# Normalized linear attention, learned coupling cycles, gated feed-forward, final layer norm

A Trainium2 kernel in raw Bass, and a series of changes to it. Each change is traced through the code, then its result is given.

Eight batches of 512 tokens pass through layer norm, linear attention with exponential features, a small network that yields coupling factors for twelve slots (three cycles of four batch pairs), and a gated feed-forward in three chunks per batch. Each engine runs its own instruction queue; TensorE writes PSUM banks, ScalarE applies the table functions, VectorE and GpSimd do the elementwise work, and the sync queue moves data. Memory is reused heavily: `pq_flat` later backs `hid`, `sg`, `u2`, `un` and `yb`, and one bank of `bank67` holds half of `ps_num`, then `ps_z`, `ps_ax` and `ps_last[1]` in turn. Order between queues comes from counted semaphores, and `link` makes a queue wait for its own instruction.

## The inputs

The reference program's inputs, by name, type and shape:

~~~text
L0_attn_x: float32 [8, 512, 128]
L0_attn_Wqkv: float32 [128, 384]
L0_attn_bqkv: float32 [384]
L0_attn_Wg: float32 [128, 341]
L0_attn_bg: float32 [341]
L0_attn_Wu: float32 [128, 341]
L0_attn_bu: float32 [341]
L0_attn_Wd: float32 [341, 128]
L0_attn_bd: float32 [128]
L0_attn_g1: float32 [128]
L0_attn_b1: float32 [128]
L0_attn_g2: float32 [128]
L0_attn_b2: float32 [128]
L0_ffn_cn_w1: float32 [128, 128]
L0_ffn_cn_b1: float32 [128]
L0_ffn_cn_w2: float32 [128, 64]
L0_ffn_cn_b2: float32 [64]
L0_ffn_cn_w3: float32 [64, 32]
L0_ffn_cn_b3: float32 [32]
L0_ffn_cn_w4: float32 [32, 1]
L0_ffn_cn_b4: float32 [1]
L0_ffn_gc_w1: float32 [128, 64]
L0_ffn_gc_b1: float32 [64]
L0_ffn_gc_w2: float32 [64, 32]
L0_ffn_gc_b2: float32 [32]
L0_ffn_gc_w3: float32 [32, 1]
L0_ffn_gc_b3: float32 [1]
L0_ffn_adaptive_range: float32 [1]
~~~

## The kernel

This version passes the check below. Parts that the changes do not touch are left out, as marked.

~~~python
from contextlib import ExitStack
import concourse.bass as bass
from concourse import mybir
F32 = mybir.dt.float32
F32R = mybir.dt.float32r
BF16 = mybir.dt.bfloat16
ALU = mybir.AluOpType
ACT = mybir.ActivationFunctionType
P = 128
BATCHES, SEQ, D = 8, 512, 128
TILES = SEQ // P
NTILE = BATCHES * TILES
HID = 2 * 512 // 3
CHUNKS = -(-HID // P)
CHUNK_ROWS = [min(P, HID - c * P) for c in range(CHUNKS)]
ACT_NORMS = 5
PAIRS = BATCHES // 2
CYCLES = 3
HALVES = ((0, 1), (2, 3))
SLOTS = CYCLES * PAIRS
LN_EPS, ATTN_EPS = 1e-5, 1e-6
BASE_COUPLING, W_GLOBAL, W_TOKEN = 0.1, 0.7, 0.3
BLK = D // 4
COLS = ["bq", "bk", "bv", "bd", "cn_b1", "cn_b2", "cn_b3", "cn_b4", "range", "gc_b1", "gc_b2", "gc_b3", "g1", "b1"] + \
    [f"bg{c}" for c in range(CHUNKS)] + [f"bu{c}" for c in range(CHUNKS)]
COL = {name: i for i, name in enumerate(COLS)}
SMALL = {"cn_w2": 64, "cn_w3": 64, "cn_w4": 4, "gc_w1": 64, "gc_w2": 32, "gc_w3": P, "eye": P}
SMALL_AT = {n: sum(list(SMALL.values())[:i]) for i, n in enumerate(SMALL)}
def gated_block(nc, x, w_first, w_small, w_ffn, w_down, cols, rows, out):
    x_dram = x.rearrange("b (p t) d -> b p (t d)", t=TILES)
    out_dram = out.rearrange("b (p t) d -> b p (t d)", t=TILES)
    with ExitStack() as ctx:
        def sb(name, shape, dt=F32):
            return ctx.enter_context(nc.sbuf_tensor(name, shape, dt))
        def sem(name):
            return ctx.enter_context(nc.semaphore(name))
# ... lines 37 to 55 left out
        def sm(name, rows_=P):
            return small[0:rows_, SMALL_AT[name]:SMALL_AT[name] + SMALL[name]]
# ... lines 58 to 79 left out
        def in_pq(at, n):
            return pq_flat[:, at * SEQ:(at + n) * SEQ]
        hid = [in_pq(3 * i, 3).rearrange("p (c n) -> p c n", c=CHUNKS) for i in range(2)]
        sg = [in_pq(6 + i, 1) for i in range(2)]
        u2 = [in_pq(8 + i, 1).rearrange("p (t d) -> p t d", t=TILES) for i in range(2)]
        un = [in_pq(10 + i, 1).rearrange("p (t d) -> p t d", t=TILES) for i in range(2)]
        yb = [in_pq(12 + i, 1).rearrange("p (t d) -> p t d", t=TILES) for i in range(2)]
        st = [sb(f"st{i}", [P, BATCHES, TILES, 6]) for i in range(3)]
        mv = [sb(f"mv{i}", [P, BATCHES, TILES, 2]) for i in range(3)]
        nm = [sb(f"nm{i}", [P, BATCHES, TILES]) for i in range(3)]
        ve = [sb(f"ve{i}", [P, BATCHES, TILES]) for i in range(3)]
        rstd = [sb(f"rstd{i}", [P, BATCHES, TILES]) for i in range(3)]
        nmr = [sb(f"nmr{i}", [P, BATCHES, TILES]) for i in range(3)]
        den = sb("den", [P, BATCHES, TILES])
        rden = sb("rden", [P, BATCHES, TILES])
        sum_hi, sum_lo, ctx_sum = sb("sum_hi", [P, BATCHES]), sb("sum_lo", [P, BATCHES]), sb("ctx_sum", [P, BATCHES])
        gh1, gh2, gt = sb("gh1", [P, BATCHES]), sb("gh2", [P, BATCHES]), sb("gt", [P, BATCHES])
        base = sb("base", [P, BATCHES])
        tt = sb("tt", [P, SLOTS, 2, TILES])
        cpl = sb("cpl", [P, SLOTS, 2, TILES])
        ab = sb("ab", [P, PAIRS, 6, 2 * TILES])
        bank = [ctx.enter_context(nc.psum_tensor(f"bank{i}", [P, SEQ], F32)) for i in range(6)]
        bank67 = ctx.enter_context(nc.psum_tensor("bank67", [P, TILES, SEQ // 2], F32))
        ps_xT, ps_x1T, ps_q, ps_k, ps_kv, ps_num = bank[0], bank[0], bank[2], [bank[3], bank[4], bank[1]], bank[5], bank67
        ps_h1, ps_h2 = [bank[3], bank[4]], [bank[1], bank[2]]
        ps_h3 = bank[5][:, 0:SEQ // 2]
        ps_bias = bank[1][:, 0:SEQ // 2].bitcast(BF16)
        ps_gf = bank[2][:, 0:3 * BATCHES].rearrange("p (a b) -> p a b", a=3)
        ps_bf = bank[5][:, 440:440 + 2 * CHUNKS]
        ps_z = bank67[:, 0, 0:SLOTS * 8].rearrange("p (s n) -> p s n", s=SLOTS)
        ps_gate = [bank[0][:], bank67[:, 2:4].rearrange("p a n -> p (a n)")]
        ps_up, ps_down = [bank[3], bank[4]], [bank[1], bank[2]]
        ps_last = [bank[2], bank67[:, 0], bank[0], bank[3]]
        ps_un = bank[5][:].rearrange("p (t d) -> p t d", t=TILES)
        ps_ax = bank67[:, 0:2].rearrange("p a n -> p (a n)").rearrange("p (t d) -> p t d", t=TILES)
        x_loaded = [sem(f"x_loaded{b}") for b in range(BATCHES)]
        first_loaded, small_loaded, ffn_loaded = sem("first_loaded"), sem("small_loaded"), sem("ffn_loaded")
        down_loaded, cols_loaded, rows_loaded = sem("down_loaded"), sem("cols_loaded"), sem("rows_loaded")
        sign_ready, first_hi_ready, centred = sem("sign_ready"), sem("first_hi_ready"), sem("centred")
        first_ready, bias_ready, ffn_ready, bffn_ps, bffn_ready = [
            sem(n) for n in ("first_ready", "bias_ready", "ffn_ready", "bffn_ps", "bffn_ready")]
        ffn_step, pool_const, cols_ready, consts_ready = sem("ffn_step"), sem("pool_const"), sem("cols_ready"), sem("consts_ready")
        eye_ready, split_ready, bias_ps, rstd0_ready = [
            sem(n) for n in ("eye_ready", "split_ready", "bias_ps", "rstd0_ready")]
        dve_step, pool_step = sem("dve_step"), sem("pool_step")
        st_ready, mv_ready, mean_ready = [[sem(f"{n}{i}") for i in range(3)] for n in ("st_ready", "mv_ready", "mean_ready")]
        rstd_ready = [None, sem("rstd_ready1"), sem("rstd_ready2")]
        xn_ready, tx_ready = sem("xn_ready"), sem("tx_ready")
        xT_ps, xT_hi_ready, xT_lo_ready = sem("xT_ps"), sem("xT_hi_ready"), sem("xT_lo_ready")
        q_ps, eq_ready, qf_ready = sem("q_ps"), sem("eq_ready"), sem("qf_ready")
        k_ps, ek_ready, kf_ready, v_ready, pq_ready = [sem(n) for n in ("k_ps", "ek_ready", "kf_ready", "v_ready", "pq_ready")]
        kv_ps, kv_ready, num_ps, u1_ready = sem("kv_ps"), sem("kv_ready"), sem("num_ps"), sem("u1_ready")
        den_ready, rden_ready, x1n_ready, x1T_ps, x1_hi_ready, x1_lo_ready, x1g_ready = [
            sem(n) for n in ("den_ready", "rden_ready", "x1n_ready", "x1T_ps", "x1_hi_ready", "x1_lo_ready", "x1g_ready")]
        ctx_ready, gf_ps, gf_act, base_ready = sem("ctx_ready"), sem("gf_ps"), sem("gf_act"), sem("base_ready")
        h1_ps, h1_ready, h2_ps, h2_ready = sem("h1_ps"), sem("h1_ready"), sem("h2_ps"), sem("h2_ready")
        h3_ps, h3_ready, z_ps, tt_ready = sem("h3_ps"), sem("h3_ready"), sem("z_ps"), sem("tt_ready")
        r_ready, s_ready, cpl_ready, ab_ready, ax_ready, o_ready = [
            sem(n) for n in ("r_ready", "s_ready", "cpl_ready", "ab_ready", "ax_ready", "o_ready")]
        gate_ps, up_ps, sg_ready, hid_ready = sem("gate_ps"), sem("up_ps"), sem("sg_ready"), sem("hid_ready")
        down_ps, u2_ready, un_ready = sem("down_ps"), sem("u2_ready"), sem("un_ready")
        g_ready, mn_ready, y_ready = sem("g_ready"), sem("mn_ready"), sem("y_ready")
        y_stored = [sem("y_stored0"), sem("y_stored1")]
        block = ctx.enter_context(nc.Block())
        @block.sync
        def _(sp):
            sp.dma_start(x_tok[:, 0], x_dram[0]).then_inc(x_loaded[0], 16)
            sp.dma_start(col[:], cols).then_inc(cols_loaded, 16)
            sp.dma_start(small[:], w_small).then_inc(small_loaded, 16)
            sp.dma_start(first_raw[:], w_first).then_inc(first_loaded, 16)
            sp.dma_start(x_tok[:, 1], x_dram[1]).then_inc(x_loaded[1], 16)
            sp.dma_start(x_tok[:, 2], x_dram[2]).then_inc(x_loaded[2], 16)
            sp.dma_start(row[:], rows.to_broadcast([P, row.shape[1]])).then_inc(rows_loaded, 16)
            sp.dma_start(ffn_raw[:], w_ffn).then_inc(ffn_loaded, 16)
            sp.dma_start(wd[:], w_down).then_inc(down_loaded, 16)
            for b in range(3, BATCHES):
                sp.dma_start(x_tok[:, b], x_dram[b]).then_inc(x_loaded[b], 16)
            for b in range(BATCHES - 1):
                sp.wait_ge(y_ready, b + 1)
                sp.dma_start(out_dram[b], yb[b % 2]).then_inc(y_stored[b % 2], 16)
            b = BATCHES - 1
            for half, tiles in enumerate(HALVES):
                sp.wait_ge(y_ready, b + half + 1)
                sp.dma_start(out_dram[b][:, tiles[0] * D:(tiles[-1] + 1) * D],
                             u2[b % 2][:, tiles[0]:tiles[-1] + 1].rearrange("p t d -> p (t d)")).then_inc(y_stored[b % 2], 16)
            sp.wait_ge(y_stored[0], 16 * (BATCHES // 2))
            sp.wait_ge(y_stored[1], 16 * (BATCHES // 2 + 1))
        @block.gpsimd
        def _(pool):
            steps = [0]
            def link(ins):
                steps[0] += 1
                ins.then_inc(pool_step, 1)
                pool.wait_ge(pool_step, steps[0])
            def power(i, b, tiles=range(TILES), half=0):
                pool.wait_ge(mean_ready[i], b + half + 1)
                ts = slice(tiles[0], tiles[-1] + 1)
                link(pool.tensor_scalar(ve[i][:, b, ts], mv[i][:, b, ts, 1], 1.0, LN_EPS, ALU.mult, ALU.add))
                return pool.tensor_tensor(rstd[i][:, b, ts], ve[i][:, b, ts], minus_half[:, ts], ALU.pow)
            def norm_x(b):
                link(power(0, b))
                for t in range(TILES):
                    last = pool.tensor_scalar(xn_tok[:, b, t], x_tok[:, b, t], nm[0][:, b, t:t + 1],
                                              rstd[0][:, b, t:t + 1], ALU.add, ALU.mult)
                last.then_inc(xn_ready, 1)
            def rstd_of(i, b):
                link(power(i, b))
                pool.tensor_tensor(nmr[i][:, b], nm[i][:, b], rstd[i][:, b], ALU.mult).then_inc(rstd_ready[i], 1)
            def finish(b):
                pool.wait_ge(un_ready, b + 1)
                pool.wait_ge(y_ready, b)
                pool.wait_ge(y_stored[b % 2], 16 * (b // 2))
                link(pool.tensor_tensor(yb[b % 2], un[b % 2], tx_tok[:, b], ALU.mult))
                pool.tensor_tensor(yb[b % 2], yb[b % 2], x_tok[:, b], ALU.add).then_inc(y_ready, 1)
            def norm_x1(b):
                pool.wait_ge(rstd_ready[1], b + 1)
                pool.wait_ge(x1n_ready, b)
                pool.wait_ge(x1T_ps, b - 1)
                pool.wait_ge(x1g_ready, b - 1)
                for t in range(TILES):
                    last = pool.tensor_scalar(x1n[:, b % 2, t], u1[:, b % 2, t], nm[1][:, b, t:t + 1],
                                              rstd[1][:, b, t:t + 1], ALU.add, ALU.mult)
                last.then_inc(x1n_ready, 1)
            def scale_x1(b):
                pool.wait_ge(x1n_ready, b + 1)
                if b == 0:
                    pool.wait_ge(rows_loaded, 16)
                pool.tensor_tensor(x1g[:, b], x1n[:, b % 2], row_g1.unsqueeze(1).to_broadcast([P, TILES, D]),
                                   ALU.mult).then_inc(x1g_ready, 1)
            def twist_x(b):
                pool.wait_ge(xn_ready, b + 1)
                for to, frm, s in ((0, 2, 1.0), (1, 3, -1.0), (2, 0, -1.0), (3, 1, 1.0)):
                    last = pool.tensor_scalar(tx_tok[:, b, :, to * BLK:(to + 1) * BLK],
                                              xn_tok[:, b, :, frm * BLK:(frm + 1) * BLK], s, 0.0, ALU.mult, ALU.add)
                last.then_inc(tx_ready, 1)
            def s_pair(j):
                pool.wait_ge(r_ready, 2 * (j + 1))
                n0, n1 = 2 * TILES * j, 2 * TILES * (j + 1)
                c0 = cpl[:, j].rearrange("p a t -> p (a t)").unsqueeze(2).to_broadcast([P, 2 * TILES, D])
                link(pool.tensor_tensor(pq[:, n0:n1, 0], pq[:, n0:n1, 0], c0, ALU.mult))
                pool.tensor_tensor(pq[:, n0:n1, 1], pq[:, n0:n1, 1], pq[:, n0:n1, 0],
                                   ALU.subtract).then_inc(s_ready, 1)
            def scalars_2(j):
                pool.wait_ge(cpl_ready, PAIRS + j + 1)
                c0, c1 = [cpl[:, j + PAIRS * n].rearrange("p a t -> p (a t)") for n in range(2)]
                a1, b1, t0 = [ab[:, j, i] for i in (0, 1, 4)]
                link(pool.tensor_tensor(t0, c0, c1, ALU.mult))
                pool.tensor_scalar(a1, t0, -1.0, 1.0, ALU.mult, ALU.add)
                link(pool.tensor_tensor(b1, c0, c1, ALU.add))
            def scalars_3(j):
                pool.wait_ge(cpl_ready, 2 * PAIRS + j + 1)
                c2 = cpl[:, j + 2 * PAIRS].rearrange("p a t -> p (a t)")
                a1, b1, a, b, t0, t1 = [ab[:, j, i] for i in range(6)]
                pool.tensor_tensor(t1, c2, b1, ALU.mult)
                link(pool.tensor_tensor(t0, c2, a1, ALU.mult))
                pool.tensor_tensor(a, a1, t1, ALU.subtract)
                pool.tensor_tensor(b, b1, t0, ALU.add).then_inc(ab_ready, 1)
            def gate_rows(b):
                pool.wait_ge(g_ready, b + 1)
                pool.tensor_tensor(tx_tok[:, b], xn_tok[:, b], row_g2.unsqueeze(1).to_broadcast([P, TILES, D]),
                                   ALU.mult)
                link(pool.tensor_tensor(xn_tok[:, b], xn_tok[:, b],
                                        row_b2.unsqueeze(1).to_broadcast([P, TILES, D]), ALU.mult))
                pool.tensor_tensor(x_tok[:, b], x_tok[:, b], xn_tok[:, b], ALU.add).then_inc(mn_ready, 1)
            pool.memset(minus_half[:], -0.5).then_inc(pool_const, 1)
            pool.wait_ge(pool_const, 1)
# ... lines 246 to 258 left out
                    scale_x1(b - 3)
            for j in range(PAIRS):
                s_pair(j)
            for b in (BATCHES - 2, BATCHES - 1):
                scale_x1(b)
            for j in range(PAIRS):
                scalars_2(j)
            for j in range(PAIRS):
                scalars_3(j)
            for b in range(BATCHES):
                gate_rows(b)
                if b == BATCHES - 1:
                    pool.wait_ge(mn_ready, b)
                    finish(BATCHES - 3)
                if b >= 1:
                    rstd_of(2, b - 1)
            for half, tiles in enumerate(HALVES):
                power(2, BATCHES - 1, tiles, half).then_inc(rstd_ready[2], 1)
        @block.scalar
        def _(act):
            def hi_x(b):
                act.wait_ge(xT_ps, b + 1)
                if b >= 2:
                    act.wait_ge(k_ps, TILES * (b - 1))
                act.activation(xT_hi[:, b % 2], ps_xT[:], ACT.Identity,
                               accum_out=sum_hi[:, b:b + 1]).then_inc(xT_hi_ready, 1)
            def exp_q(b):
                act.wait_ge(q_ps, b + 1)
                if b >= 2:
                    act.wait_ge(qf_ready, b - 1)
                act.activation(eq[:, b % 2], ps_q[:], ACT.Exp, bias=minus_one[:, 0:1]).then_inc(eq_ready, 1)
            def token_tile(n):
                act.wait_ge(k_ps, n + 1)
                if n >= 3:
                    act.wait_ge(kf_ready, n - 2)
                act.activation(ek[:, n % 3], ps_k[n % 3][:, 0:D], ACT.Exp, bias=minus_one[:, 0:1]).then_inc(ek_ready, 1)
                if n >= 3:
                    act.wait_ge(kv_ps, n - 2)
                act.copy(v1[:, n % 3, 0:D], ps_k[n % 3][:, D:2 * D]).then_inc(v_ready, 1)
                act.copy(pq[:, n].rearrange("p a d -> p (a d)"), ps_k[n % 3][:, 2 * D:4 * D]).then_inc(pq_ready, 1)
# ... lines 299 to 308 left out
            def hi_x1(b):
                act.wait_ge(x1T_ps, b + 1)
                act.copy(x1_hi[:, b], ps_x1T[:]).then_inc(x1_hi_ready, 1)
            def global_act(i):
                act.wait_ge(gf_ps, i + 1)
                if i == 2:
                    act.activation(gt[:], ps_gf[:, 2], ACT.Tanh, scale=0.5, bias=half_gb3[:, 0:1]).then_inc(gf_act, 1)
                else:
                    m, dst, name = ((64, gh1, "gc_b1"), (32, gh2, "gc_b2"))[i]
                    act.activation(dst[0:m], ps_gf[0:m, i], ACT.Gelu, scale=1.0 / SEQ if i == 0 else 1.0,
                                   bias=col[0:m, COL[name]:COL[name] + 1]).then_inc(gf_act, 1)
            def gelu_1(s, pars=(0, 1)):
                for par in pars:
                    m = 2 * s + par
                    act.wait_ge(h1_ps, m + 1)
                    if s >= 2:
                        act.wait_ge(h2_ps, s - 1)
                    act.activation(h1[:, s % 2, par], ps_h1[par][:], ACT.Gelu,
                                   bias=col[:, COL["cn_b1"]:COL["cn_b1"] + 1]).then_inc(h1_ready, 1)
            def gelu_2(s):
                act.wait_ge(h2_ps, s + 1)
                if s >= 2:
                    act.wait_ge(h3_ps, s - 1)
                for ch in range(2):
                    cs = slice(ch * 256, (ch + 1) * 256)
                    act.activation(h2[:, s % 2, cs], ps_h2[s % 2][:, cs], ACT.Gelu,
                                   bias=col[:, COL["cn_b2"]:COL["cn_b2"] + 1]).then_inc(h2_ready, 1)
            def gelu_3(s):
                act.wait_ge(h3_ps, s + 1)
                if s >= 2:
                    act.wait_ge(z_ps, s - 1)
                act.activation(h3[:, s % 2], ps_h3, ACT.Gelu,
                               bias=col[:, COL["cn_b3"]:COL["cn_b3"] + 1]).then_inc(h3_ready, 1)
            def tanh_z(s):
                act.wait_ge(z_ps, s + 1)
                act.activation(tt[:, s].rearrange("p par (ch u) -> p u ch par", ch=2),
                               ps_z[:, s].rearrange("p (u ch par) -> p u ch par", u=2, ch=2), ACT.Tanh,
                               bias=half_b4[:, 0:1], scale=0.5).then_inc(tt_ready, 1)
            def scale_xn(b):
                act.wait_ge(ab_ready, b // 2 + 1)
                if b == 0:
                    act.wait_ge(tt_ready, SLOTS)
                else:
                    act.wait_ge(o_ready, b)
                for t in range(TILES):
                    i = TILES * (b % 2) + t
                    last = act.mul(ps_ax[:, t], xn_tok[:, b, t], ab[:, b // 2, 2, i:i + 1])
                last.then_inc(ax_ready, 1)
            def silu_o(b):
                act.wait_ge(o_ready, b + 1)
                act.activation(xn_tok[:, b], xn_tok[:, b], ACT.Silu).then_inc(g_ready, 1)
            def silu_gate(n):
                b, c = divmod(n, CHUNKS)
                act.wait_ge(gate_ps, n + 1)
                if n >= 2:
                    act.wait_ge(hid_ready, n - 1)
                if n == 0:
                    act.wait_ge(bffn_ready, 1)
                m = CHUNK_ROWS[c]
                act.activation(sg[n % 2][0:m], ps_gate[n % 2][0:m], ACT.Silu,
                               bias=bffn[0:m, c:c + 1]).then_inc(sg_ready, 1)
            def norm_2(b):
                act.wait_ge(rstd_ready[2], b + 1)
                if b == BATCHES - 3:
                    act.wait_ge(y_ready, b - 1)
                elif b >= 1:
                    act.wait_ge(y_ready, b if b < BATCHES - 3 else b - 1)
                for t in range(TILES):
                    last = act.activation(un[b % 2][:, t] if b == BATCHES - 3 else ps_un[:, t], u2[b % 2][:, t],
                                          ACT.Identity, scale=rstd[2][:, b, t:t + 1], bias=nmr[2][:, b, t:t + 1])
                last.then_inc(un_ready, 1)
            act.wait_ge(small_loaded, 16)
            act.copy(eye_bf[:], eye).then_inc(eye_ready, 1)
            act.wait_ge(consts_ready, 1)
            act.wait_ge(sign_ready, 1)
            act.copy(first_hi[:], first_raw[:]).then_inc(first_hi_ready, 1)
            hi_x(0)
            for b in range(BATCHES):
                exp_q(b)
# ... lines 388 to 400 left out
            global_act(2)
            for s in range(SLOTS - 2):
                gelu_2(s)
                if s in (0, 2, 4):
# ... lines 405 to 409 left out
                gelu_1(s + 2, (1,))
            gelu_2(SLOTS - 2)
            tanh_z(SLOTS - 3)
            gelu_2(SLOTS - 1)
            gelu_3(SLOTS - 2)
            tanh_z(SLOTS - 2)
            gelu_3(SLOTS - 1)
            tanh_z(SLOTS - 1)
            for b in range(BATCHES + 1):
                if b < BATCHES:
                    silu_gate(CHUNKS * b)
                    if b == 0:
                        scale_xn(0)
                    silu_gate(CHUNKS * b + 1)
                    if b + 1 < BATCHES:
                        scale_xn(b + 1)
                    silu_gate(CHUNKS * b + 2)
                if b == 0:
                    silu_o(0)
                if b >= 2:
                    norm_2(b - 2)
                if b + 1 < BATCHES:
                    silu_o(b + 1)
        @block.vector
        def _(dve):
            steps = [0]
            def mark(ins):
                steps[0] += 1
                ins.then_inc(dve_step, 1)
                return ins
            def link(ins):
                mark(ins)
                dve.wait_ge(dve_step, steps[0])
            def measure(i, b, src, tiles=range(TILES)):
                for t in tiles:
                    last = dve.bn_stats(st[i][:, b, t], src[:, t])
                last.then_inc(st_ready[i], 1)
            def moments(i, b, tiles=range(TILES), half=0):
                dve.wait_ge(st_ready[i], b + half + 1)
                for t in tiles:
                    last = dve.bn_aggr(mv[i][:, b, t], st[i][:, b, t])
                last.then_inc(mv_ready[i], 1)
            def negate_mean(i, b, tiles=range(TILES), half=0):
                dve.wait_ge(mv_ready[i], b + half + 1)
                ts = slice(tiles[0], tiles[-1] + 1)
                dve.tensor_scalar(nm[i][:, b, ts], mv[i][:, b, ts, 0], -1.0, None, ALU.mult).then_inc(mean_ready[i], 1)
            def stats(i, b, src):
                measure(i, b, src)
                moments(i, b)
                negate_mean(i, b)
            def stats_x(b):
                dve.wait_ge(x_loaded[b], 16)
                stats(0, b, x_tok[:, b])
            def norm_first(b):
                dve.wait_ge(rstd0_ready, 1)
                for t in range(TILES):
                    last = dve.tensor_scalar(xn_tok[:, b, t], x_tok[:, b, t], nm[0][:, b, t:t + 1],
                                             rstd[0][:, b, t:t + 1], ALU.add, ALU.mult)
                last.then_inc(xn_ready, 1)
            def lo_x(b):
                dve.wait_ge(xT_hi_ready, b + 1)
                if b >= 2:
                    dve.wait_ge(k_ps, TILES * (b - 1))
                dve.scalar_tensor_tensor(out=xT_lo[:, b % 2], in0=ps_xT[:], scalar=1.0,
                                         in1=xT_hi[:, b % 2].bitcast(F32), op0=ALU.mult, op1=ALU.subtract,
                                         accum_out=sum_lo[:, b:b + 1]).then_inc(xT_lo_ready, 1)
            def feature_q(b):
                dve.wait_ge(eq_ready, b + 1)
                if b >= 2:
                    dve.wait_ge(num_ps, b - 1)
                dve.scalar_tensor_tensor(out=qf[:, b % 2], in0=eq[:, b % 2], scalar=1.0, in1=ps_q[:],
                                         op0=ALU.min, op1=ALU.max).then_inc(qf_ready, 1)
            def feature_k(n):
                dve.wait_ge(pq_ready, n + 1)
                if n >= 3:
                    dve.wait_ge(kv_ps, n - 2)
                dve.scalar_tensor_tensor(out=kf[:, n % 3], in0=ek[:, n % 3], scalar=1.0, in1=ps_k[n % 3][:, 0:D],
                                         op0=ALU.min, op1=ALU.max).then_inc(kf_ready, 1)
            def copy_kv(b):
                dve.wait_ge(kv_ps, TILES * (b + 1))
                if b >= 2:
                    dve.wait_ge(num_ps, b - 1)
                dve.tensor_copy(kv_sb[:, b % 2], ps_kv[:, 0:D + 1]).then_inc(kv_ready, 1)
            def add_eps(b):
                dve.wait_ge(num_ps, b + 1)
                dve.tensor_scalar(den[:, b], ps_num[:, :, D], ATTN_EPS, None, ALU.add).then_inc(den_ready, 1)
            def invert_den(b):
                dve.wait_ge(den_ready, b + 1)
                dve.reciprocal(rden[:, b], den[:, b]).then_inc(rden_ready, 1)
            def attend(b):
                dve.wait_ge(rden_ready, b + 1)
                if b >= 2:
                    dve.wait_ge(x1n_ready, b - 1)
                for t in range(TILES):
                    last = dve.scalar_tensor_tensor(out=u1[:, b % 2, t], in0=ps_num[:, t, 0:D],
                                                    scalar=rden[:, b, t:t + 1], in1=xn_tok[:, b, t],
                                                    op0=ALU.mult, op1=ALU.add)
                last.then_inc(u1_ready, 1)
            def measure_u1(b):
                dve.wait_ge(u1_ready, b + 1)
                measure(1, b, u1[:, b % 2])
            def stats_u1(b):
                measure_u1(b)
                moments(1, b)
                negate_mean(1, b)
            def lo_x1(b):
                dve.wait_ge(x1_hi_ready, b + 1)
                dve.tensor_tensor(x1_lo[:, b], ps_x1T[:], x1_hi[:, b].bitcast(F32), ALU.subtract).then_inc(x1_lo_ready, 1)
            def coupling(s):
                j = s % PAIRS
                dve.wait_ge(tt_ready, s + 1)
                if s == 0:
                    dve.wait_ge(base_ready, 1)
                dve.scalar_tensor_tensor(out=cpl[:, s], in0=tt[:, s], scalar=gain[:, 1:2],
                                         in1=base[:, 2 * j:2 * j + 2].unsqueeze(2).to_broadcast([P, 2, TILES]),
                                         op0=ALU.mult, op1=ALU.add).then_inc(cpl_ready, 1)
            def next_r(s):
                cycle, j = divmod(s, PAIRS)
                dve.wait_ge(cpl_ready, s + 1)
                if cycle == 1:
                    dve.wait_ge(s_ready, j + 1)
                for i in range(2 * TILES):
                    n = 2 * TILES * j + i
                    ins = dve.scalar_tensor_tensor(out=r_tok[:, n], in0=pq[:, n, 1],
                                                    scalar=cpl[:, s, i // TILES, i % TILES:i % TILES + 1],
                                                    in1=pq[:, n, 0] if cycle == 0 else r_tok[:, n],
                                                    op0=ALU.mult, op1=ALU.add)
                    if i % TILES == TILES - 1:
                        ins.then_inc(r_ready, 1)
            def o3(b):
                j = b // 2
                dve.wait_ge(ax_ready, b + 1)
                for t in range(TILES):
                    i = TILES * (b % 2) + t
                    last = dve.scalar_tensor_tensor(out=xn_tok[:, b, t], in0=tx_tok[:, b, t],
                                                    scalar=ab[:, j, 3, i:i + 1], in1=ps_ax[:, t],
                                                    op0=ALU.mult, op1=ALU.add)
                last.then_inc(o_ready, 1)
            def hidden(n):
                b, c = divmod(n, CHUNKS)
                m = CHUNK_ROWS[c]
                dve.wait_ge(up_ps, n + 1)
                dve.wait_ge(sg_ready, n + 1)
                if b >= 2:
                    dve.wait_ge(down_ps, b - 1)
                dve.scalar_tensor_tensor(out=hid[b % 2][0:m, c], in0=ps_up[n % 2][0:m],
                                         scalar=bffn[0:m, CHUNKS + c:CHUNKS + c + 1], in1=sg[n % 2][0:m],
                                         op0=ALU.add, op1=ALU.mult).then_inc(hid_ready, 1)
            def residual_2(b):
                dve.wait_ge(down_ps, b + 1)
                dve.wait_ge(x1g_ready, b + 1)
                if b >= 2:
                    dve.wait_ge(un_ready, b - 1)
                dve.tensor_tensor(u2[b % 2], ps_down[b % 2][:].rearrange("p (t d) -> p t d", t=TILES), x1g[:, b],
                                  ALU.add).then_inc(u2_ready, 1)
                dve.wait_ge(u2_ready, b + 1)
                stats(2, b, u2[b % 2])
            def residual_last(half):
                b = BATCHES - 1
                dve.wait_ge(down_ps, BATCHES + half)
                if half == 0:
                    dve.wait_ge(x1g_ready, BATCHES)
                    dve.wait_ge(un_ready, b - 1)
                for t in HALVES[half]:
                    last = dve.tensor_tensor(u2[b % 2][:, t], ps_last[t][:, 0:D], x1g[:, b, t], ALU.add)
                last.then_inc(u2_ready, 1)
            def measure_last(half):
                dve.wait_ge(u2_ready, BATCHES + half)
                measure(2, BATCHES - 1, u2[(BATCHES - 1) % 2], HALVES[half])
            def finish(b):
                dve.wait_ge(un_ready, b + 1)
                dve.wait_ge(mn_ready, b + 1)
                if b >= 2:
                    dve.wait_ge(y_stored[b % 2], 16 * (b // 2))
                link(dve.tensor_tensor(ps_un, ps_un, tx_tok[:, b], ALU.mult))
                if b == BATCHES - 2:
                    dve.wait_ge(y_ready, b)
                dve.tensor_tensor(yb[b % 2], ps_un, x_tok[:, b], ALU.add).then_inc(y_ready, 1)
            def centre_last(half):
                b = BATCHES - 1
                dve.wait_ge(mean_ready[2], BATCHES + half)
                if half == 0:
                    dve.wait_ge(mn_ready, BATCHES)
                for t in HALVES[half]:
                    last = dve.scalar_tensor_tensor(out=u2[b % 2][:, t], in0=u2[b % 2][:, t],
                                                    scalar=nm[2][:, b, t:t + 1], in1=tx_tok[:, b, t],
                                                    op0=ALU.add, op1=ALU.mult)
                last.then_inc(centred, 1)
            def finish_last(half):
                b = BATCHES - 1
                dve.wait_ge(centred, half + 1)
                dve.wait_ge(rstd_ready[2], BATCHES + half)
                for t in HALVES[half]:
                    last = dve.scalar_tensor_tensor(out=u2[b % 2][:, t], in0=u2[b % 2][:, t],
                                                    scalar=rstd[2][:, b, t:t + 1], in1=x_tok[:, b, t],
                                                    op0=ALU.mult, op1=ALU.add)
                last.then_inc(y_ready, 1)
            def split_bias():
                dve.wait_ge(cols_loaded, 16)
                dve.tensor_scalar(bias_col[:, 0:2], col[:, 0:2], 1.0, None, ALU.add)
                dve.tensor_copy(bias_col[:, 2:3], col[:, 2:3])
                link(dve.tensor_tensor(bias_col[:, 3:4], col[:, 3:4], col[:, COL["b1"]:COL["b1"] + 1], ALU.add))
                for part in range(3):
                    last = dve.tensor_copy(bias_split[:, :, part], bias_col[:])
                    if part < 2:
                        link(last)
                        link(dve.tensor_tensor(bias_col[:], bias_col[:], bias_split[:, :, part], ALU.subtract))
                last.then_inc(split_ready, 1)
# ... lines 618 to 646 left out
            for b in range(BATCHES):
# ... lines 648 to 653 left out
                if b == BATCHES - 1:
                    dve.wait_ge(xT_lo_ready, BATCHES)
                    dve.tensor_tensor(ctx_sum[:], sum_hi[:], sum_lo[:], ALU.add).then_inc(ctx_ready, 1)
                if b >= 1:
                    copy_kv(b - 1)
# ... lines 659 to 700 left out
            for c, m in enumerate(CHUNK_ROWS):
                last = dve.tensor_tensor(bffn[0:m, c::CHUNKS], ps_bf[0:m, c::CHUNKS],
                                         col[0:m, COL["bg0"] + c::CHUNKS], ALU.add)
            last.then_inc(bffn_ready, 1)
            stats_u1(BATCHES - 1)
            lo_x1(BATCHES - 3)
            dve.wait_ge(gf_act, 3)
            dve.tensor_scalar(base[:], gt[:], gain[:, 0:1], BASE_COUPLING, ALU.mult, ALU.add).then_inc(base_ready, 1)
            for s in range(SLOTS):
                coupling(s)
                if s < 2 * PAIRS:
                    next_r(s)
                    if s in (1, 3):
                        lo_x1(BATCHES - 2 + s // 2)
            for b in range(BATCHES):
                hidden(CHUNKS * b)
                if b >= 3:
                    finish(b - 3)
                if b == 0:
                    o3(0)
                hidden(CHUNKS * b + 1)
                if b + 1 < BATCHES:
                    o3(b + 1)
                hidden(CHUNKS * b + 2)
                if b >= 1:
                    residual_2(b - 1)
            last = BATCHES - 1
            residual_last(0)
            measure_last(0)
# ... lines 730 to 741 left out
        def _(pe):
            def transposes(dst, src):
                for t in range(TILES):
                    last = pe.transpose(dst[:, t * P:(t + 1) * P], src[:, t], eye)
                return last
            def transpose_x(b):
                pe.wait_ge(xn_ready, b + 1)
                if b >= 1:
                    pe.wait_ge(xT_lo_ready, b)
                if b >= 5:
                    pe.wait_ge(x1_lo_ready, b - 4)
                transposes(ps_xT, xn_tok[:, b]).then_inc(xT_ps, 1)
            def project_q(b):
                pe.wait_ge(xT_hi_ready, b + 1)
# ... lines 756 to 777 left out
            def sum_kv(n):
                b, t = divmod(n, TILES)
                pe.wait_ge(kf_ready, n + 1)
                pe.wait_ge(v_ready, n + 1)
                if t == 0 and b >= 1:
                    pe.wait_ge(kv_ready, b)
                pe.matmul(ps_kv[:, 0:D + 1], kf[:, n % 3], v1[:, n % 3], start=(t == 0),
                          stop=(t == TILES - 1)).then_inc(kv_ps, 1)
# ... lines 786 to 794 left out
            def transpose_x1(b):
                pe.wait_ge(x1n_ready, b + 1)
                if b >= 1:
                    pe.wait_ge(x1_lo_ready, b)
                pe.wait_ge(xT_lo_ready, min(b + 5, BATCHES))
                transposes(ps_x1T, x1n[:, b % 2]).then_inc(x1T_ps, 1)
            def layer_1(s, pars=(0, 1)):
                cycle, j = divmod(s, PAIRS)
                for par in pars:
                    m = 2 * s + par
                    if cycle >= 1:
                        pe.wait_ge(r_ready, m - 2 * PAIRS + 1)
                    if m >= 2:
                        pe.wait_ge(h1_ready, m - 1)
# ... lines 809 to 811 left out
            def layer_2(s):
                pe.wait_ge(h1_ready, 2 * s + 2)
                if s >= 2:
                    pe.wait_ge(h2_ready, 2 * (s - 1))
                for par in range(2):
                    last = pe.matmul(ps_h2[s % 2][64 * par:64 * par + 64, :], sm("cn_w2"), h1[:, s % 2, par],
                                     start=True, stop=True)
                last.then_inc(h2_ps, 1)
# ... lines 820 to 829 left out
            def layer_4(s):
                pe.wait_ge(h3_ready, s + 1)
                if s == 0:
                    pe.wait_ge(u1_ready, BATCHES)
                else:
                    pe.wait_ge(tt_ready, s)
                for u in range(2):
                    last = pe.matmul(ps_z[:, s, 4 * u:4 * u + 4], h3[:, s % 2, u * P:(u + 1) * P], sm("cn_w4"),
                                     start=True, stop=True)
                last.then_inc(z_ps, 1)
            def global_layer(i):
                if i == 0:
                    pe.wait_ge(ctx_ready, 1)
                    pe.matmul(ps_gf[0:64, 0], sm("gc_w1"), ctx_sum[:], start=True, stop=True).then_inc(gf_ps, 1)
                else:
                    pe.wait_ge(gf_act, i)
                    k, m, src, w = ((64, 32, gh1, "gc_w2"), (32, P, gh2, "gc_w3"))[i - 1]
                    pe.matmul(ps_gf[0:m, i], sm(w, k), src[0:k], start=True, stop=True).then_inc(gf_ps, 1)
# ... lines 848 to 878 left out
                        last = pe.matmul(dst[:, t * P:(t + 1) * P], hid[b % 2][0:m, c, t * P:(t + 1) * P],
                                         wd[0:m, c], start=False, stop=(c == CHUNKS - 1))
                if tiles[-1] == TILES - 1:
                    last.then_inc(down_ps, 1)
            def down_last():
                b = BATCHES - 1
                for t in range(TILES):
                    if t == 0:
                        pe.wait_ge(u2_ready, b - 1)
                    if t == 1:
                        pe.wait_ge(o_ready, BATCHES)
                    if t == 2:
                        pe.wait_ge(hid_ready, CHUNKS * (b + 1) - 1)
                    pe.matmul(ps_last[t][:, 0:D], ones_bf[:, 0:P], bias3[:, 3 * D:4 * D], start=True, stop=False)
                    for c in range(CHUNKS - 1):
                        pe.wait_ge(hid_ready, CHUNKS * b + c + 1)
                        m = CHUNK_ROWS[c]
                        pe.matmul(ps_last[t][:, 0:D], hid[b % 2][0:m, c, t * P:(t + 1) * P], wd[0:m, c],
                                  start=False, stop=False)
                pe.wait_ge(hid_ready, CHUNKS * (b + 1))
                c = CHUNKS - 1
                m = CHUNK_ROWS[c]
                for tiles in HALVES:
                    for t in tiles:
                        last = pe.matmul(ps_last[t][:, 0:D], hid[b % 2][0:m, c, t * P:(t + 1) * P], wd[0:m, c],
                                         start=False, stop=True)
                    last.then_inc(down_ps, 1)
# ... lines 906 to 949 left out
            layer_2(SLOTS - 1)
            pe.wait_ge(h1_ready, 2 * SLOTS)
            pe.wait_ge(ffn_ready, 1)
            pe.wait_ge(x1_lo_ready, BATCHES)
# ... lines 954 to 959 left out
            gate_up(1)
            pe.wait_ge(h2_ready, 2 * SLOTS)
            pe.wait_ge(down_loaded, 16)
            for b in range(BATCHES):
# ... lines 964 to 969 left out
def kernel(**inputs):
# ... lines 971 to 977 left out
    def padded(v, rows, at=0):
        out = np.zeros((rows,) + v.shape[1:], f32)
        out[at:at + v.shape[0]] = v
        return out
# ... lines 982 to 994 left out
    cols = [w["cn_b1"], np.tile(w["cn_b2"], 2), np.tile(w["cn_b3"], 4), np.repeat(w["cn_b4"], P),
# ... lines 996 to 1005 left out
    for name, v in sent.items():
        v = np.ascontiguousarray(v)
        arrays[f"in_{name}"] = v
        args.append(nc.dram_tensor(f"in_{name}", v.shape, mybir.dt.from_np(v.dtype), kind="ExternalInput").ap())
    out = nc.dram_tensor("out", sent["x"].shape, F32, kind="ExternalOutput").ap()
# ... lines 1011 to 1014 left out
~~~

## The check

Each version is built for the chip and then run in the instruction-level simulator with its race detector on. The run must end, and the outputs must be finite and agree with the reference within bounds. A version can fail by a data race (a PSUM bank conflict among them), a semaphore race, a deadlock, NaN or inf, wrong values, a read of memory that it has not written, or a refusal by the build. The simulator fills memory that was never written with NaN and refuses most reads of bytes that still belong to an earlier tile.

## Change 1, to the kernel above

~~~diff
--- before.py
+++ after.py
@@ -581,10 +581,10 @@
                 dve.wait_ge(mn_ready, b + 1)
                 if b >= 2:
                     dve.wait_ge(y_stored[b % 2], 16 * (b // 2))
-                link(dve.tensor_tensor(ps_un, ps_un, tx_tok[:, b], ALU.mult))
                 if b == BATCHES - 2:
                     dve.wait_ge(y_ready, b)
-                dve.tensor_tensor(yb[b % 2], ps_un, x_tok[:, b], ALU.add).then_inc(y_ready, 1)
+                link(dve.tensor_tensor(yb[b % 2], un[b % 2], tx_tok[:, b], ALU.mult))
+                dve.tensor_tensor(yb[b % 2], yb[b % 2], x_tok[:, b], ALU.add).then_inc(y_ready, 1)
             def centre_last(half):
                 b = BATCHES - 1
                 dve.wait_ge(mean_ready[2], BATCHES + half)
~~~

The change makes the vector engine's `finish` multiply `un[b % 2]` into `yb[b % 2]` and add there, instead of working in `ps_un`, after all its waits. Two things are to be checked: whether `norm_2` writes `un[b % 2]` for every batch that this `finish` handles, and whether `yb[b % 2]` is free of its earlier store when the multiply writes it.

On VectorE the batch loop calls `finish(b - 3)`, which covers batches 0 to 4, and the test `b == BATCHES - 2` serves batch 6; GpSimd calls `finish(BATCHES - 3)` for batch 5. `norm_2` picks its output by `un[b % 2][:, t] if b == BATCHES - 3 else ps_un[:, t]`. Batch 5 therefore lands in `un[1]`, while batches 0 to 4 and 6 land in `ps_un`, which is `bank[5]`. `dve.wait_ge(un_ready, b + 1)` orders the multiply after `norm_2(b)`, but for these six batches `norm_2(b)` wrote the other buffer. The multiply reads what that 512-column slice of `pq_flat` held before.

`yb[b % 2]` leaves by a DMA that adds 16 to `y_stored[b % 2]`. Batch `b` has `b // 2` earlier batches of its parity, and `dve.wait_ge(y_stored[b % 2], 16 * (b // 2))` stands ahead of the multiply, 48 for batch 6. `link` ends the multiply before the add. This place holds.

The stale factor is multiplied by `tx_tok[:, b]`, added to `x_tok[:, b]` and stored, so six of eight batches come out with wrong values.

Verdict: it gives wrong values.

Result: the version gave wrong values.

~~~text
output 0 (8, 512, 128): relative error 2.566e+00 (under 2e-2 is asked for); farthest at (6, 303, 83): -102.02088928222656 for -2.599792003631592
~~~

## Change 2, to the kernel above

~~~diff
--- before.py
+++ after.py
@@ -109,9 +109,7 @@
         ps_z = bank67[:, 0, 0:SLOTS * 8].rearrange("p (s n) -> p s n", s=SLOTS)
         ps_gate = [bank[0][:], bank67[:, 2:4].rearrange("p a n -> p (a n)")]
         ps_up, ps_down = [bank[3], bank[4]], [bank[1], bank[2]]
-        ps_last = [bank[2], bank67[:, 0], bank[0], bank[3]]
-        ps_un = bank[5][:].rearrange("p (t d) -> p t d", t=TILES)
-        ps_ax = bank67[:, 0:2].rearrange("p a n -> p (a n)").rearrange("p (t d) -> p t d", t=TILES)
+        ps_last = [bank[2], bank[5], bank[0], bank[3]]
         x_loaded = [sem(f"x_loaded{b}") for b in range(BATCHES)]
         first_loaded, small_loaded, ffn_loaded = sem("first_loaded"), sem("small_loaded"), sem("ffn_loaded")
         down_loaded, cols_loaded, rows_loaded = sem("down_loaded"), sem("cols_loaded"), sem("rows_loaded")
@@ -233,7 +231,12 @@
                 pool.tensor_tensor(t1, c2, b1, ALU.mult)
                 link(pool.tensor_tensor(t0, c2, a1, ALU.mult))
                 pool.tensor_tensor(a, a1, t1, ALU.subtract)
-                pool.tensor_tensor(b, b1, t0, ALU.add).then_inc(ab_ready, 1)
+                link(pool.tensor_tensor(b, b1, t0, ALU.add))
+            def ax_pair(j):
+                pool.wait_ge(tx_ready, 2 * j + 2)
+                for b in (2 * j, 2 * j + 1):
+                    a = ab[:, j, 2, TILES * (b % 2):TILES * (b % 2) + TILES].unsqueeze(2).to_broadcast([P, TILES, D])
+                    pool.tensor_tensor(xn_tok[:, b], xn_tok[:, b], a, ALU.mult).then_inc(ax_ready, 1)
             def gate_rows(b):
                 pool.wait_ge(g_ready, b + 1)
                 pool.tensor_tensor(tx_tok[:, b], xn_tok[:, b], row_g2.unsqueeze(1).to_broadcast([P, TILES, D]),
@@ -265,6 +268,7 @@
                 scalars_2(j)
             for j in range(PAIRS):
                 scalars_3(j)
+                ax_pair(j)
             for b in range(BATCHES):
                 gate_rows(b)
                 if b == BATCHES - 1:
@@ -344,16 +348,6 @@
                 act.activation(tt[:, s].rearrange("p par (ch u) -> p u ch par", ch=2),
                                ps_z[:, s].rearrange("p (u ch par) -> p u ch par", u=2, ch=2), ACT.Tanh,
                                bias=half_b4[:, 0:1], scale=0.5).then_inc(tt_ready, 1)
-            def scale_xn(b):
-                act.wait_ge(ab_ready, b // 2 + 1)
-                if b == 0:
-                    act.wait_ge(tt_ready, SLOTS)
-                else:
-                    act.wait_ge(o_ready, b)
-                for t in range(TILES):
-                    i = TILES * (b % 2) + t
-                    last = act.mul(ps_ax[:, t], xn_tok[:, b, t], ab[:, b // 2, 2, i:i + 1])
-                last.then_inc(ax_ready, 1)
             def silu_o(b):
                 act.wait_ge(o_ready, b + 1)
                 act.activation(xn_tok[:, b], xn_tok[:, b], ACT.Silu).then_inc(g_ready, 1)
@@ -369,13 +363,11 @@
                                bias=bffn[0:m, c:c + 1]).then_inc(sg_ready, 1)
             def norm_2(b):
                 act.wait_ge(rstd_ready[2], b + 1)
-                if b == BATCHES - 3:
+                if b >= 2:
                     act.wait_ge(y_ready, b - 1)
-                elif b >= 1:
-                    act.wait_ge(y_ready, b if b < BATCHES - 3 else b - 1)
                 for t in range(TILES):
-                    last = act.activation(un[b % 2][:, t] if b == BATCHES - 3 else ps_un[:, t], u2[b % 2][:, t],
-                                          ACT.Identity, scale=rstd[2][:, b, t:t + 1], bias=nmr[2][:, b, t:t + 1])
+                    last = act.activation(un[b % 2][:, t], u2[b % 2][:, t], ACT.Identity,
+                                          scale=rstd[2][:, b, t:t + 1], bias=nmr[2][:, b, t:t + 1])
                 last.then_inc(un_ready, 1)
             act.wait_ge(small_loaded, 16)
             act.copy(eye_bf[:], eye).then_inc(eye_ready, 1)
@@ -418,14 +410,11 @@
             for b in range(BATCHES + 1):
                 if b < BATCHES:
                     silu_gate(CHUNKS * b)
-                    if b == 0:
-                        scale_xn(0)
-                    silu_gate(CHUNKS * b + 1)
-                    if b + 1 < BATCHES:
-                        scale_xn(b + 1)
-                    silu_gate(CHUNKS * b + 2)
                 if b == 0:
                     silu_o(0)
+                if b < BATCHES:
+                    silu_gate(CHUNKS * b + 1)
+                    silu_gate(CHUNKS * b + 2)
                 if b >= 2:
                     norm_2(b - 2)
                 if b + 1 < BATCHES:
@@ -542,7 +531,7 @@
                 for t in range(TILES):
                     i = TILES * (b % 2) + t
                     last = dve.scalar_tensor_tensor(out=xn_tok[:, b, t], in0=tx_tok[:, b, t],
-                                                    scalar=ab[:, j, 3, i:i + 1], in1=ps_ax[:, t],
+                                                    scalar=ab[:, j, 3, i:i + 1], in1=xn_tok[:, b, t],
                                                     op0=ALU.mult, op1=ALU.add)
                 last.then_inc(o_ready, 1)
             def hidden(n):
@@ -581,10 +570,10 @@
                 dve.wait_ge(mn_ready, b + 1)
                 if b >= 2:
                     dve.wait_ge(y_stored[b % 2], 16 * (b // 2))
-                link(dve.tensor_tensor(ps_un, ps_un, tx_tok[:, b], ALU.mult))
                 if b == BATCHES - 2:
                     dve.wait_ge(y_ready, b)
-                dve.tensor_tensor(yb[b % 2], ps_un, x_tok[:, b], ALU.add).then_inc(y_ready, 1)
+                link(dve.tensor_tensor(yb[b % 2], un[b % 2], tx_tok[:, b], ALU.mult))
+                dve.tensor_tensor(yb[b % 2], yb[b % 2], x_tok[:, b], ALU.add).then_inc(y_ready, 1)
             def centre_last(half):
                 b = BATCHES - 1
                 dve.wait_ge(mean_ready[2], BATCHES + half)
@@ -712,12 +701,12 @@
                     next_r(s)
                     if s in (1, 3):
                         lo_x1(BATCHES - 2 + s // 2)
+                if s == SLOTS - 2:
+                    o3(0)
             for b in range(BATCHES):
                 hidden(CHUNKS * b)
                 if b >= 3:
                     finish(b - 3)
-                if b == 0:
-                    o3(0)
                 hidden(CHUNKS * b + 1)
                 if b + 1 < BATCHES:
                     o3(b + 1)
@@ -885,8 +874,6 @@
                 for t in range(TILES):
                     if t == 0:
                         pe.wait_ge(u2_ready, b - 1)
-                    if t == 1:
-                        pe.wait_ge(o_ready, BATCHES)
                     if t == 2:
                         pe.wait_ge(hid_ready, CHUNKS * (b + 1) - 1)
                     pe.matmul(ps_last[t][:, 0:D], ones_bf[:, 0:P], bias3[:, 3 * D:4 * D], start=True, stop=False)
~~~

The change moves the `ax` scaling to GpSimd, in place in `xn_tok`, keeps `norm_2`'s output in `un`, issues `o3(0)` earlier and puts `ps_last[1]` in `bank[5]`. Two things are to be checked: whether `ax_pair` runs after every other reader of the unscaled `xn_tok` and before `o3`, and whether the `y_ready` waits in `norm_2` protect `un[b % 2]` until `finish` has read it.

In the printed lines the unscaled `xn_tok` is read by `transpose_x`, `attend` and `twist_x`; `o3` now reads the scaled rows. `ax_pair(j)` follows `scalars_3(j)`, which waits for `cpl_ready` 9 + j. VectorE issues `coupling(8)` only past `dve.wait_ge(xT_lo_ready, BATCHES)`, behind all eight `xT_ps` increments, and past `stats_u1(BATCHES - 1)`, whose `u1_ready` wait of 8 covers every `attend`. `pool.wait_ge(tx_ready, 2 * j + 2)` covers the pair's twists. Each multiply then raises `ax_ready` once, in batch order, and `o3(b)` waits for b + 1. `o3(0)` needs `cpl_ready` 9, already queued ahead of it. Both orders hold.

For batches 0 and 1 the slice was last used as `pq`, and `rstd_ready[2]` follows `residual_2`, which VectorE issues behind every `next_r`. From batch 2 on, `un[b % 2]` was last read by `finish(b - 2)`. `finish(5)` waits for `y_ready` 5 and `finish(6)` for 6, so counts rise in batch order, and `y_ready` b - 1 covers `finish(b - 2)`. There `link` ends the read of `un` before the add raises `y_ready`.

`ps_last[1]` in `bank[5]` follows `ps_h3`, whose last read raises `h3_ready` 12, awaited by `layer_4(11)` on TensorE itself; `ps_bf` was read before every `hidden`.

Verdict: it passes the check.

Result: the version passed the check.

## Change 3, to the kernel above

~~~diff
--- before.py
+++ after.py
@@ -346,9 +346,7 @@
                                bias=half_b4[:, 0:1], scale=0.5).then_inc(tt_ready, 1)
             def scale_xn(b):
                 act.wait_ge(ab_ready, b // 2 + 1)
-                if b == 0:
-                    act.wait_ge(tt_ready, SLOTS)
-                else:
+                if b >= 1:
                     act.wait_ge(o_ready, b)
                 for t in range(TILES):
                     i = TILES * (b % 2) + t
~~~

The change drops the `tt_ready` wait from `scale_xn(0)`, leaving its `ab_ready` wait, and keeps the `o_ready` wait for later batches. Two things are to be checked: whether the last `tanh_z` has read `ps_z` before `scale_xn(0)` writes the overlapping `ps_ax`, and whether every `layer_4` write to `ps_z` is ordered before that write by the waits that remain.

`ps_z` is `bank67[:, 0, 0:SLOTS * 8]`, where slot 11 takes columns 88 to 95. `ps_ax[:, 0]` covers columns 0 to 127 of the same bank. ScalarE's queue runs `tanh_z(11)`, `silu_gate(0)`, `scale_xn(0)`, and `tanh_z(11)` reports its read by `tt_ready` 12. The wait that remains is `ab_ready` 1, from `scalars_3(0)`, which needs `cpl_ready` 9 and so `tt_ready` 9. `coupling(11)` waits for `tt_ready` 12, but it feeds `scalars_3(3)` and `ab_ready` 4. The first write into `ps_ax[:, 0]` is not ordered behind the read of columns 88 to 95: a write-after-read race.

`layer_4(11)` raises `z_ps` to 12, and `act.wait_ge(z_ps, s + 1)` in `tanh_z(11)` holds the queue for it. The Trainium skill's TensorE page has matmuls complete in program order, so all twelve slots are written. That place holds.

On a chip the read would most likely be over: the Trainium skill's ScalarE page gives back-to-back ACTIVATEs an overlap of about 93 ns, and `silu_gate(0)` streams 512 columns between. The check's race rule is what breaks.

Verdict: it fails with a data race.

Result: the version failed with a data race.

~~~text
RaceCondition: Single-core race (core 0)
WRITE(bank67) without proper synchronization with prior op READ(bank67) which is Activation instruction #217, but this WRITE is only synchronized with Activation instructions through #216.
Prior Instruction I-921 : ACT Activation wait:S[z_ps]>=12 out=[dt.float32@tt_set+88:[[96, 128], [1, 2], [2, 2], [4, 2]]] in=[dt.float32@bank67_set+88:[[1024, 128], [1, 8]], dt.float32@half_b4_set:[[1, 128], [1, 1]], 0.5, 0] func=ActivationFunctionType.Tanh  update:S[tt_ready]++1
Current Instruction I-926 : ACT Activation wait:S[ab_ready]>=1 out=[dt.float32@bank67_set:[[1024, 128], [1, 128]]] in=[dt.float32@xn_tok_set:[[4096, 128], [1, 128]], 0, dt.float32@ab_set+16:[[192, 128], [1, 1]], 0] func=ActivationFunctionType.Identity 
~~~

## Change 4, on top of change 2

~~~diff
--- before.py
+++ after.py
@@ -109,7 +109,9 @@
         ps_z = bank67[:, 0, 0:SLOTS * 8].rearrange("p (s n) -> p s n", s=SLOTS)
         ps_gate = [bank[0][:], bank67[:, 2:4].rearrange("p a n -> p (a n)")]
         ps_up, ps_down = [bank[3], bank[4]], [bank[1], bank[2]]
-        ps_last = [bank[2], bank[5], bank[0], bank[3]]
+        ps_last = [bank[2], bank67[:, 0], bank[0], bank[3]]
+        ps_un = bank[5][:].rearrange("p (t d) -> p t d", t=TILES)
+        ps_ax = bank67[:, 0:2].rearrange("p a n -> p (a n)").rearrange("p (t d) -> p t d", t=TILES)
         x_loaded = [sem(f"x_loaded{b}") for b in range(BATCHES)]
         first_loaded, small_loaded, ffn_loaded = sem("first_loaded"), sem("small_loaded"), sem("ffn_loaded")
         down_loaded, cols_loaded, rows_loaded = sem("down_loaded"), sem("cols_loaded"), sem("rows_loaded")
@@ -132,8 +134,8 @@
         ctx_ready, gf_ps, gf_act, base_ready = sem("ctx_ready"), sem("gf_ps"), sem("gf_act"), sem("base_ready")
         h1_ps, h1_ready, h2_ps, h2_ready = sem("h1_ps"), sem("h1_ready"), sem("h2_ps"), sem("h2_ready")
         h3_ps, h3_ready, z_ps, tt_ready = sem("h3_ps"), sem("h3_ready"), sem("z_ps"), sem("tt_ready")
-        r_ready, s_ready, cpl_ready, ab_ready, ax_ready, o_ready = [
-            sem(n) for n in ("r_ready", "s_ready", "cpl_ready", "ab_ready", "ax_ready", "o_ready")]
+        r_ready, s_ready, cpl_ready, ax_ready, o_ready = [
+            sem(n) for n in ("r_ready", "s_ready", "cpl_ready", "ax_ready", "o_ready")]
         gate_ps, up_ps, sg_ready, hid_ready = sem("gate_ps"), sem("up_ps"), sem("sg_ready"), sem("hid_ready")
         down_ps, u2_ready, un_ready = sem("down_ps"), sem("u2_ready"), sem("un_ready")
         g_ready, mn_ready, y_ready = sem("g_ready"), sem("mn_ready"), sem("y_ready")
~~~

The change returns `ps_last[1]` to `bank67[:, 0]`, defines the views `ps_un` and `ps_ax` again, and removes the semaphore `ab_ready`. Two things are to be checked: whether every earlier access to the bank of `bank67[:, 0]` is ordered before `down_last` writes it without an `o_ready` wait, and whether no remaining instruction or wait needs `ab_ready`.

`bank67` has four rows of 256 fp32, so `bank67[:, 0:2]` is one 2 KiB bank, used earlier as `ps_num` and `ps_z`. In the version it starts from, `o3` takes `xn_tok[:, b, t]` as `in1`. `ps_num` is read by `add_eps` and `attend`; `layer_4(0)`, on TensorE itself, waits for `u1_ready` 8, behind all of them. `ps_z` is written by TensorE and read by `tanh_z`. `tanh_z(11)` raises `tt_ready` to 12, which `coupling(11)` awaits on VectorE ahead of every `hidden`. `down_last` waits for `hid_ready` 22 and 23 in its `t == 0` pass, before `t == 1` writes `bank67[:, 0]`. So every earlier access has ended without an `o_ready` wait.

`ab_ready` was raised in `scalars_3` and awaited in `scale_xn`. In the version it starts from, `scalars_3` ends with `link(pool.tensor_tensor(b, b1, t0, ALU.add))` and `scale_xn` is gone; `o3` waits for `ax_ready`, raised after that link. Targets and names both shrink from six to five, so they still match. `ps_un` and `ps_ax` only name views, since `norm_2` and `finish` work in `un`.

Verdict: it passes the check.

Result: the version passed the check.
